# A change to a kernel

A Trainium2 kernel in raw Bass. Each change is traced through the code before it is run; then its result is given, and at the end why.

## The inputs

The reference program's inputs, by name, type and shape:

~~~text
x: float32 [2, 64, 64, 256]
L0_conv_Wq: float32 [256, 256]
L0_conv_Wk: float32 [256, 256]
L0_conv_Wv1: float32 [256, 256]
L0_conv_Wv2: float32 [256, 256]
L0_conv_Wo: float32 [256, 256]
L0_conv_ln_agg_g: float32 [256]
L0_conv_ln_agg_b: float32 [256]
L0_conv_W1: float32 [256, 512]
L0_conv_b1: float32 [512]
L0_conv_W2: float32 [512, 256]
L0_conv_b2: float32 [256]
L0_conv_ln_out_g: float32 [256]
L0_conv_ln_out_b: float32 [256]
L1_conv_mh_in_w: float32 [1160, 256]
L1_conv_mh_conv_w: float32 [640, 1, 4]
L1_conv_mh_conv_b: float32 [640]
L1_conv_mh_dt_bias: float32 [8]
L1_conv_mh_A_log: float32 [8]
L1_conv_mh_D: float32 [8]
L1_conv_mh_norm_w: float32 [512]
L1_conv_mh_out_w: float32 [256, 512]
L1_conv_mv_in_w: float32 [1160, 256]
L1_conv_mv_conv_w: float32 [640, 1, 4]
L1_conv_mv_conv_b: float32 [640]
L1_conv_mv_dt_bias: float32 [8]
L1_conv_mv_A_log: float32 [8]
L1_conv_mv_D: float32 [8]
L1_conv_mv_norm_w: float32 [512]
L1_conv_mv_out_w: float32 [256, 512]
L1_conv_fc_w: float32 [256, 1024]
L1_conv_fc_b: float32 [256]
~~~

## The kernel

This version passes the check below. Parts that the changes do not touch are left out, as marked.

~~~python
from contextlib import ExitStack
import concourse.bass as bass
from concourse import mybir
F32 = mybir.dt.float32
F32R = mybir.dt.float32r
ALU = mybir.AluOpType
ACT = mybir.ActivationFunctionType
AX_X = mybir.AxisListType.X
P = 128
BANK = 512
B, N, E = 2, 64, 256
H = 8
DK = E // H
PAIRS = H // 2
# ... lines 15 to 18 left out
STRIPS = 4
STRIP_D = DK // STRIPS
SPLIT = (("hi", "hi"), ("lo", "hi"), ("hi", "lo"))
EPS = 1e-5
SCALE = DK ** -0.5
# ... lines 24 to 45 left out
    eng.sem_inc(passed, 1)
class Tools:
    def __init__(self, nc, ctx, tag):
        self.nc, self.ctx, self.tag = nc, ctx, tag
    def sb(self, name, shape, dt=F32, side="left"):
        return self.ctx.enter_context(self.nc.sbuf_tensor(f"{self.tag}_{name}", shape, dt, side=side))
    def banks(self, n=8):
        return [self.ctx.enter_context(self.nc.psum_tensor(f"{self.tag}_bank{i}", [P, BANK], F32)) for i in range(n)]
    def sem(self, name):
        return self.nc.alloc_semaphore(name=f"{self.tag}_{name}")
class Chain:
    def __init__(self, eng, sem, base=0):
        self.eng, self.sem, self.base, self.n = eng, sem, base, 0
    def mark(self, ins):
        self.n += 1
        ins.then_inc(self.sem, 1)
    def value(self):
        return self.base + self.n
    def wait(self):
        self.eng.wait_ge(self.sem, self.value())
    def link(self, ins):
        self.mark(ins)
        self.wait()
def make_identity(pool, ident, sem):
    pool.memset(ident[:, :], 0.0).then_inc(sem, 1)
    pool.wait_ge(sem, 1)
    pool.affine_select(out=ident[:, :], in_=ident[:, :], compare_op=ALU.not_equal, fill=1.0, base=0,
                       pattern=[[-1, P]], channel_multiplier=1).then_inc(sem, 1)
class Head:
    def __init__(self, nc, ctx):
        t_ = Tools(nc, ctx, "mlp")
        self.wo, self.w1, self.w2 = (t_.sb(n, shape, side="right") for n, shape in
                                     (("wo", [P, KT, E]), ("w1", [P, KT, F]), ("w2", [P, FT, E])))
        self.b1 = t_.sb("b1", [P, FT], side="right")
        self.row = {n: t_.sb(n, [P, E], side="right") for n in ("g1", "be1", "b2", "g2", "be2")}
        self.att = [t_.sb(f"att{u}", [P, KT, CHUNK], side="right") for u in range(2)]
        self.xin = [t_.sb(f"xin{u}", [P, TT, E], side="right") for u in range(2)]
def block_attention(nc, x, W, qk_dram, v_dram, out_dram, raw, head):
    NB = 3
# ... lines 85 to 90 stand in the diff
    KL = 16
    JB = 4
    JK = 8
    NK = N // JK
    STEPS = N
    XN = TOK // CHUNK
    SUMS_BY_ACT = 8
    NX = 4
    TERMS = [(k, xn, wn) for k in range(KT) for xn, wn in SPLIT]
    with ExitStack() as ctx:
        t_ = Tools(nc, ctx, "att")
        sb, sem = t_.sb, t_.sem
        bank = t_.banks(NB)
        X_ = [ctx.enter_context(nc.psum_tensor(f"att_x{u}", [P, BANK], F32)) for u in range(2)]
        v2ps = ctx.enter_context(nc.psum_tensor("att_v2ps", [P, 3 * BANK], F32))
# ... lines 106 to 112 stand in the diff
            wqk = e_.sb("wqk", [P, 2, KT, E])
            wqk_ = {n: e_.sb(f"wqk_{n}", [P, 2, KT, E], F32R) for n in ("hi", "lo")}
            qk = [e_.sb(f"qk{u}", [P, 4, CHUNK]) for u in range(2)]
        att = [sb("att0", [P, B * N, N])]
        early = ExitStack()
        with early:
            e_ = Tools(nc, early, "att")
            vs = [e_.sb(f"vs{u}", [P, TT, 2 * E]) for u in range(2)]
            xin = [e_.sb(f"xin{u}", [P, TT, E]) for u in range(NX)]
            wv = e_.sb("wv", [P, KT, 2, E])
            wv_ = {n: e_.sb(f"wv_{n}", [P, KT, 2 * E], F32R) for n in ("hi", "lo")}
            xT = {n: [e_.sb(f"xT{u}_{n}", [P, KT, CHUNK], F32R) for u in range(2)] for n in ("hi", "lo")}
        att.append(sb("att1", [P, B * N, N]))
# ... lines 126 to 132 stand in the diff
        v1_loaded, v2_loaded = [sem(f"v1_loaded{u}") for u in range(2)], sem("v2_loaded")
        scored, s_copied, least_found = sem("scored"), sem("s_copied"), sem("least_found")
        summed = sem("summed")
        exped, inverted, normed = sem("exped"), sem("inverted"), sem("normed")
        turned, t_copied, t_by_dve = sem("turned"), sem("t_copied"), sem("t_by_dve")
        qk_w_loaded, v_w_loaded, w_split = sem("qk_w_loaded"), sem("v_w_loaded"), sem("w_split")
        x_loaded = [sem(f"x_loaded{u}") for u in range(NX)]
        transposed, xT_hi_ready, xT_lo_ready = sem("transposed"), sem("xT_hi_ready"), sem("xT_lo_ready")
        qk_done, v_done = sem("qk_done"), sem("v_done")
        qk_by, v_by = [[sem(f"{n}_by_{e}") for e in ("act", "dve")] for n in ("qk", "v")]
        qk_stored, v_stored = [[sem(f"{n}_stored{u}") for u in range(2)] for n in ("qk", "v")]
        v2_in_sb, v2_in_ps, v2_read = sem("v2_in_sb"), sem("v2_in_ps"), sem("v2_read")
        w_zeroed, w_built = sem("w_zeroed"), sem("w_built")
        av_by_dve, av_by_pool, i_done = sem("av_by_dve"), sem("av_by_pool"), sem("i_done")
        o_copied, o_stored = sem("o_copied"), [sem(f"o_stored{u}") for u in range(2)]
        head_loaded = sem("head_loaded")
        v1_dram = v_dram.rearrange("(b i l) (v r h d) -> v r b h l i d", b=B, i=N, v=2, r=PAIRS, h=2)[0]
        v2_dram = v_dram.rearrange("(b l j) (v r h d) -> v r b h l j d", b=B, l=N, v=2, r=PAIRS, h=2)[1]
        v2d = v2ps[:, 0:DD * N].rearrange("p (d j) -> p d j", d=DD)
        v2raw = v2in[:, :, :].rearrange("p j d -> p d j")
        part = [v2ps[:, u * BANK:(u + 1) * BANK] for u in range(3)]
        T_ = [[X_[0][:, :], X_[1][:, :]], part[1:3]]
        Q_ = [b[:, :] for b in bank] + part
        x_rows = x.rearrange("(g t p) c -> g p t c", t=TT, p=P)
        qk_out = qk_dram.rearrange("(m p) t -> p m t", p=P)
        v_out = v_dram.rearrange("(g t p) c -> g p t c", t=TT, p=P)
        mixed = out_dram.rearrange("(k p) t -> p k t", p=P)
        def att_copied(n):
            return 8 + n * (N // JB)
        def out_rows(c, e):
            pr, b = c // 2, c % 2
            lo, width = b * N * N + e * 2 * EB * N, 2 * EB * N
            return out_dram[pr * 2 * DK:(pr + 1) * 2 * DK, lo:lo + width]\
                .rearrange("(x d) (q r j) -> d r x q j", d=STRIP_D, q=EB, r=2)
        SCORES_AT = {v: range(4 * (v - 2), 4 * (v - 1)) for v in range(2, 6)}
        EXPS_BESIDE = {v: v - 6 for v in range(6, 14)}
        SUM_BESIDE = {v: v - 7 for v in range(7, 15)}
        TURN_BESIDE = {v: v - 8 for v in range(8, 16)}
        NC = PAIRS * B
        NE, STORED = N // 2 // EB, 16 * 2 * STRIP_D
        GROUPS_PER_STEP = [1, 2] * 5 + [1] + [0] * 53
        GROUPS = [range(sum(GROUPS_PER_STEP[:m]), sum(GROUPS_PER_STEP[:m + 1])) for m in range(STEPS)]
# ... lines 175 to 184 stand in the diff
        @block.sync
        def _(sp):
            def load_x(u):
                if u < 2 * XN:
                    need(sp, transposed, 2 * (u - NX) + 2)
                    sp.dma_start(xin[u % NX][:, :, :], x_rows[u % XN]).then_inc(x_loaded[u % NX], 16)
            def load_v2(c):
                for h2 in range(2):
                    sp.dma_start(v2in[h2 * N:(h2 + 1) * N, :, :], v2_dram[c // 2, c % 2, h2]).then_inc(v2_loaded, 16)
            def load_v1(c, half):
                for h2 in range(2):
                    sp.dma_start(v1[half][h2 * N:(h2 + 1) * N, :, :],
                                 v1_dram[c // 2, c % 2, h2][:, half * (N // 2):(half + 1) * (N // 2)])\
                        .then_inc(v1_loaded[half], 16)
            def store(c, e):
                last = c * (N // 2) + (e + 1) * EB == NC * (N // 2)
                for q0, q1 in ((0, EB // 2), (EB // 2, EB)) if last else ((0, EB),):
                    sp.wait_ge(o_copied, c * (N // 2) + e * EB + q1)
                    for d8 in range(STRIP_D // 2 if q1 - q0 < EB and q1 == EB else STRIP_D):
                        for r in range(2):
                            sp.dma_start(out_rows(c, e)[d8, r][:, q0:q1],
                                         ev[e % 2][r * STRIP_D + d8:P:16, q0:q1, d8 * N:(d8 + 1) * N])\
                                .then_inc(o_stored[e % 2], 16)
            load_x(0)
            for m, name in enumerate(("Wq", "Wk")):
                sp.dma_start(wqk[:, m], W[name].rearrange("(k p) n -> p k n", p=P)).then_inc(qk_w_loaded, 16)
            load_x(1)
            for m, name in enumerate(("Wv1", "Wv2")):
                sp.dma_start(wv[:, :, m], W[name].rearrange("(k p) n -> p k n", p=P)).then_inc(v_w_loaded, 16)
            for u in range(2, XN + 4):
                load_x(u)
            for v in range(4, 15):
                load_x(XN + v)
            for u in range(2):
                sp.wait_ge(v_stored[u], XN // 4 * 16)
            load_v2(0)
            for half in range(2):
                load_v1(0, half)
            load_x(XN + 15)
            for u in range(2):
                sp.wait_ge(v_stored[u], XN // 2 * 16)
            for c in range(NC):
                if c + 1 < NC:
                    sp.wait_ge(v2_in_sb, c + 1)
                    sp.wait_ge(v2_in_ps, 3 * c + 3)
                    load_v2(c + 1)
                for e in range(NE):
                    store(c, e)
                    if c + 1 < NC and e in (3, 6):
                        sp.wait_ge(w_built, (c * 8 + (4 if e == 3 else 8)) * 4)
                        load_v1(c + 1, 0 if e == 3 else 1)
            for u in range(2):
                sp.wait_ge(o_stored[u], STORED * (NC * NE // 2 + u))
# ... lines 238 to 243 stand in the diff
                                     v2.unsqueeze(1).broadcast_to((P, 2, d1 - d0, N)), ALU.mult)
        def wait_for_att(eng, t):
            if t == 0:
                eng.wait_ge(t_by_dve, N // JB // 2)
                eng.wait_ge(v_done, XN * TT)
            if t % STEPS == 0:
                eng.wait_ge(t_copied, att_copied(t // STEPS))
        @block.gpsimd
        def _(pool):
            for u in range(2):
                pool.memset(kb[u][:, :, :, :], 0.0).then_inc(kb_zeroed, 1)
            make_identity(pool, ident, ident_set)
            for u in range(2):
                pool.memset(w[u][:, :, :, :, :], 0.0).then_inc(w_zeroed, 1)
            def norm(n, k):
                pool.wait_ge(inverted, n * NK + k + 1)
                v = raw[:, k * JK:(k + 1) * JK, :, :]
                pool.tensor_tensor(v, v, rinv[:, k * JK:(k + 1) * JK, :].unsqueeze(3).broadcast_to((P, JK, 2, N)),
                                   ALU.mult).then_inc(normed, 1)
            for t in range(XN):
                for e in range(2):
                    pool.wait_ge(qk_by[e], 2 * t + 2)
                pool.dma_start(qk_out[:, :, t * CHUNK:(t + 1) * CHUNK], qk[t % 2][:, :, :]).then_inc(qk_stored[t % 2], 16)
            for v in range(XN):
                if v in SUM_BESIDE:
                    norm(0, SUM_BESIDE[v])
                for e in range(2):
                    pool.wait_ge(v_by[e], 2 * v + 2)
                pool.dma_start(v_out[v], vs[v % 2][:, :, :]).then_inc(v_stored[v % 2], 16)
            for t in range(PAIRS * STEPS):
                n, m = t // STEPS + 1, t % STEPS
                c = t // (N // 2)
                wait_for_att(pool, t)
# ... lines 277 to 285 stand in the diff
                if k == 0:
                    dve.wait_ge(s_copied, (n + 1) * NG)
                dve.tensor_reduce(least[:, k * JK:(k + 1) * JK, :], raw[:, k * JK:(k + 1) * JK, :, :], AX_X, ALU.min)\
                    .then_inc(least_found, 1)
            def invert(n, k):
                js = slice(k * JK, (k + 1) * JK)
                dve.wait_ge(exped, n * NK + k + 1)
                if n == 0 or k >= SUMS_BY_ACT:
                    dve.tensor_reduce(rsum[:, js, :], raw[:, js, :, :], AX_X, ALU.add).then_inc(summed, 1)
                    dve.wait_ge(summed, k + 1 if n == 0 else NK + (n - 1) * (NK - SUMS_BY_ACT) + k - SUMS_BY_ACT + 1)
                dve.reciprocal(rinv[:, js, :], rsum[:, js, :]).then_inc(inverted, 1)
            def copy_att(n, g):
                dve.wait_ge(turned, n * (N // JB) + g + 1)
                dve.tensor_copy(att[n % 2][:, :, g * JB:(g + 1) * JB],
                                X_[g % 2][:, :].rearrange("p (j m) -> p m j", j=JB)).then_inc(t_by_dve, 1)
            def split_w(n):
                src, loaded, parts = ((wqk[:, :, :, :], qk_w_loaded, wqk_),
                                      (wv[:, :, :, :].rearrange("p k v n -> p k (v n)"), v_w_loaded, wv_))[n]
                hi, lo = (parts[h][:] for h in ("hi", "lo"))
                dve.wait_ge(loaded, 32)
                dve.tensor_copy(hi, src).then_inc(w_split, 1)
                dve.wait_ge(w_split, 2 * n + 1)
                dve.tensor_tensor(lo, src, hi, ALU.subtract).then_inc(w_split, 1)
            def xT_lo(u):
                if u < 2 * XN:
                    for k in range(KT):
                        dve.wait_ge(xT_hi_ready, 2 * u + k + 1)
                        dve.tensor_tensor(xT["lo"][u % 2][:, k, :], T_[u // XN][k], xT["hi"][u % 2][:, k, :],
                                          ALU.subtract).then_inc(xT_lo_ready, 1)
            def evict_qk(t, m):
                if m == 1:
                    need(dve, qk_stored[t % 2], t // 2 * 16)
                dve.wait_ge(qk_done, 4 * t + m + 1)
                dve.tensor_copy(qk[t % 2][:, m, :], Q_[(4 * t + m) % 6]).then_inc(qk_by[1], 1)
            def evict_v(v, tile):
                if tile == 1:
                    need(dve, v_stored[v % 2], v // 2 * 16)
                dve.wait_ge(v_done, TT * v + tile + 1)
                dve.tensor_copy(vs[v % 2][:, tile, :], bank[(TT * v + tile) % NB][:, :]).then_inc(v_by[1], 1)
            split_w(0)
            xT_lo(0)
            for t in range(XN):
                evict_qk(t, 1)
                xT_lo(t + 1)
                evict_qk(t, 3)
                if t == 1:
                    split_w(1)
            for v in range(XN):
                if v in SUM_BESIDE:
                    invert(0, SUM_BESIDE[v])
                evict_v(v, 1)
                xT_lo(XN + v + 1)
                evict_v(v, 3)
                if v == 5:
                    least_of(0, 0)
                    least_of(0, 1)
                if v in EXPS_BESIDE and EXPS_BESIDE[v] + 2 < NK:
                    least_of(0, EXPS_BESIDE[v] + 2)
                if v in TURN_BESIDE:
                    copy_att(0, 2 * TURN_BESIDE[v] + 1)
            for t in range(PAIRS * STEPS):
                n, m = t // STEPS + 1, t % STEPS
                c, first, last = t // (N // 2), t % (N // 2) == 0, t % (N // 2) == N // 2 - 1
                wait_for_att(dve, t)
                need(dve, i_done, t - 1)
                if first or last:
                    for i, (lo, hi) in enumerate(PIECES):
                        if first:
                            dve.wait_ge(v2_in_ps, NP * c + i + 1)
                        ins = product(dve, t, v2d[:, lo:hi], lo, hi)
                        if last and i + 1 < NP:
# ... lines 357 to 363 stand in the diff
                    invert(n, INVERT_AT[m])
        @block.tensor
        def _(pe):
            pe.wait_ge(ident_set, 2)
            qv = q[:, :].rearrange("p (i l) -> p l i", l=N)
            def scores(n, g):
                c = g * LB // KL
                if g == 0:
                    pe.wait_ge(q_loaded, n * 128 + 128)
                if g * LB % KL == 0:
                    pe.wait_ge(k_loaded[c % 2], (n * (N // KL // 2) + c // 2) * 64 + 64)
                if g < 2 and n == 0:
                    pe.wait_ge(xT_lo_ready, 2 * XN)
                elif g < 2:
                    pe.wait_ge(t_copied, att_copied(n - 1) + g - 1)
                else:
                    pe.wait_ge(s_copied, n * NG + g - 1)
                for l4 in range(LB):
                    for b in range(B):
                        r = slice(b * 64, (b + 1) * 64)
                        mm = pe.matmul(X_[g % 2][r, l4 * P:(l4 + 1) * P], qv[r, g * LB + l4, :],
# ... lines 385 to 392 stand in the diff
                    mm = pe.transpose(X_[g % 2][:, j * P:(j + 1) * P],
                                      raw[:, g * JB + j].rearrange("p h l -> p (h l)"), ident[:, :])
                mm.then_inc(turned, 1)
            def rows(c, step):
                t = c * (N // 2) + step
                k, i0 = step * 2 // WB, step * 2 % WB
                if i0 == 0:
                    pe.wait_ge(w_built, (c * 8 + k + 1) * 4)
                need(pe, o_copied, t - NB + 1)
# ... lines 402 to 408 stand in the diff
                                       w[k % 2][:, i0 // 2, r, s, :],
                                       av[t % 2][:, r, s * STRIP_D:(s + 1) * STRIP_D, :], start=(r == 0), stop=(r == 1))
                mm.then_inc(i_done, 1)
            def turn_x(u):
                if u < 2 * XN:
                    pe.wait_ge(x_loaded[u % NX], u // NX * 16 + 16)
                    if u == XN:
                        for e in range(2):
                            pe.wait_ge(qk_by[e], 2 * XN - 2)
                    else:
                        need(pe, xT_lo_ready, 2 * u)
                    for k in range(KT):
                        for tile in range(TT):
                            mm = pe.transpose(T_[u // XN][k][:, tile * P:(tile + 1) * P],
                                              xin[u % NX][:, tile, k * P:(k + 1) * P], ident[:, :])
                        mm.then_inc(transposed, 1)
            def project_qk(t, m):
                r = 4 * t + m - 6
                if m == 0:
                    pe.wait_ge(xT_lo_ready, 2 * t + 2)
                if r >= 0:
                    pe.wait_ge(qk_by[r % 2], r // 2 + 1)
                for i, (k, xn, wn) in enumerate(TERMS):
                    mm = pe.matmul(Q_[(4 * t + m) % 6], wqk_[wn][:, m // 2, k, (m % 2) * P:(m % 2 + 1) * P],
                                   xT[xn][t % 2][:, k, :], start=(i == 0), stop=(i == len(TERMS) - 1))
                mm.then_inc(qk_done, 1)
            def project_v(v, tile):
                r = TT * v + tile - NB
                if tile == 0:
                    pe.wait_ge(xT_lo_ready, 2 * (XN + v) + 2)
                if v == 0:
                    pe.wait_ge(w_split, 4)
                    for e in range(2):
                        pe.wait_ge(qk_by[e], 2 * XN)
                if r >= 0:
                    pe.wait_ge(v_by[r % 2], r // 2 + 1)
                for i, (k, xn, wn) in enumerate(TERMS):
                    mm = pe.matmul(bank[(TT * v + tile) % NB][:, :], xT[xn][v % 2][:, k, tile * P:(tile + 1) * P],
                                   wv_[wn][:, k, :], start=(i == 0), stop=(i == len(TERMS) - 1))
# ... lines 448 to 465 left out
            for t in range(PAIRS * STEPS):
                n, m = t // STEPS + 1, t % STEPS
# ... lines 468 to 471 left out
                if n < PAIRS:
                    for g in GROUPS[m]:
                        scores(n, g)
                if n < PAIRS and m in TURN_AT:
                    turn(n, TURN_AT[m])
        @block.scalar
        def _(act):
            act.wait_ge(w_zeroed, 2)
            act.wait_ge(kb_zeroed, 2)
            def load_q(n, piece):
                need(act, scored, n * NG)
                b, cols = piece % B, N * N // 4
                lo = piece // B * cols
                act.dma_start(q[b * 64:(b + 1) * 64, lo:lo + cols],
                              qk_dram[n * 64:(n + 1) * 64, b * N * N + lo:b * N * N + lo + cols]).then_inc(q_loaded, 16)
            def load_k_part(n, c, b):
                need(act, scored, n * NG + (c - 1) * (KL // LB))
                for h2 in range(2):
                    lo = (2 * b + h2) * DK
                    src = qk_dram[E + n * 64 + h2 * DK:E + n * 64 + (h2 + 1) * DK,
                                  b * N * N + c * KL * N:b * N * N + (c + 1) * KL * N]
                    act.dma_start(kb[c % 2][lo:lo + DK, h2, :, :], src.rearrange("p (l j) -> p l j", l=KL))\
                        .then_inc(k_loaded[c % 2], 16)
            def load_k(n, c):
                for b in range(B):
                    load_k_part(n, c, b)
            def copy_scores(n, g):
                if g == 0:
                    need(act, turned, n * (N // JB))
                act.wait_ge(scored, n * NG + g + 1)
                act.activation(raw[:, :, :, g * LB:(g + 1) * LB],
                               X_[g % 2][:, :].rearrange("p (l h j) -> p j h l", l=LB, h=2), ACT.Copy, scale=-SCALE)\
                    .then_inc(s_copied, 1)
                c = g * LB // KL
                if g * LB % KL == KL - LB and c < 2:
                    load_k(n, c + 2)
            def exps(n, j0, j1):
                for j in range(j0, j1):
                    if j % JK == 0:
                        act.wait_ge(least_found, n * NK + j // JK + 1)
                    for h in range(2):
                        a = raw[:, j, h, :]
                        if n == 0 or j >= SUMS_BY_ACT * JK:
                            ins = act.activation(a, a, ACT.Exp, scale=-1.0, bias=least[:, j, h:h + 1])
                        else:
                            ins = act.activation(a, a, ACT.Exp, scale=-1.0, bias=least[:, j, h:h + 1],
# ... lines 518 to 523 stand in the diff
                    for u in range(2):
                        act.wait_ge(v_stored[u], XN // 2 * 16)
                act.activation(att[n % 2][:, :, g * JB:(g + 1) * JB],
                               X_[g % 2][:, :].rearrange("p (j m) -> p m j", j=JB), ACT.Copy).then_inc(t_copied, 1)
# ... lines 528 to 534 stand in the diff
                elif i + 1 < NP:
                    act.wait_ge(v2_read, (NP - 1) * (c - 1) + i + 1)
                else:
                    act.wait_ge(av_by_dve, c * (N // 2))
                lo, hi = PIECES[i]
                act.activation(v2d[:, lo:hi], v2raw[:, lo:hi], ACT.Copy).then_inc(v2_in_ps, 1)
            def build(c, k):
                half = k // 4
                if k % 4 == 0:
                    act.wait_ge(v1_loaded[half], c * 32 + 32)
                need(act, i_done, (c * 8 + k - 1) * WB // 2)
                for h2 in range(2):
                    r = slice(h2 * N, (h2 + 1) * N)
                    v = v1[half][r, (k % 4) * WB:(k % 4 + 1) * WB, :].rearrange("p (q i) (s d) -> p q i s d", i=2, s=STRIPS)
                    for i in range(2):
                        to = h2 * 16 + i * STRIP_D
                        act.activation(w[k % 2][r, :, i, :, to:to + STRIP_D], v[:, :, i], ACT.Copy).then_inc(w_built, 1)
            def evict(c, step):
                t, e = c * (N // 2) + step, step // EB
                if step % EB == 0:
                    need(act, o_stored[e % 2], (c * (NE // 2) + e // 2) * STORED)
                act.wait_ge(i_done, t + 1)
                act.activation(ev[e % 2][:, step % EB, :], bank[t % NB][:, :], ACT.Copy).then_inc(o_copied, 1)
                k = step * 2 // WB
                if step * 2 % WB == 0 and k < 7:
                    build(c, k + 1)
                if step * 2 % WB == 0 and k == 7 and c + 1 < NC:
                    build(c + 1, 0)
            def xT_hi(u):
                if u < 2 * XN:
                    if 2 <= u < XN + 2:
                        act.wait_ge(qk_done, 4 * (u - 1))
                    elif u >= XN + 2:
                        act.wait_ge(v_done, TT * (u - XN - 1))
                    for k in range(KT):
                        act.wait_ge(transposed, 2 * u + k + 1)
                        act.activation(xT["hi"][u % 2][:, k, :], T_[u // XN][k], ACT.Copy).then_inc(xT_hi_ready, 1)
            def evict_qk(t, m):
                if m == 0:
                    need(act, qk_stored[t % 2], t // 2 * 16)
                act.wait_ge(qk_done, 4 * t + m + 1)
                act.activation(qk[t % 2][:, m, :], Q_[(4 * t + m) % 6], ACT.Copy).then_inc(qk_by[0], 1)
            def evict_v(v, tile):
# ... lines 578 to 580 left out
                act.activation(vs[v % 2][:, tile, :], bank[(TT * v + tile) % NB][:, :], ACT.Copy).then_inc(v_by[0], 1)
            def load_head(i):
                if i == 0:
                    act.wait_ge(turned, PAIRS * (N // JB))
# ... lines 585 to 600 left out
            def store_last():
                act.wait_ge(o_copied, NC * (N // 2))
                for d8 in range(STRIP_D // 2, STRIP_D):
                    for r in range(2):
                        act.dma_start(out_rows(NC - 1, NE - 1)[d8, r][:, EB // 2:],
                                      ev[1][r * STRIP_D + d8:P:16, EB // 2:, d8 * N:(d8 + 1) * N]).then_inc(o_stored[1], 16)
# ... lines 607 to 611 left out
            for v in range(XN):
# ... lines 613 to 621 left out
                        act.wait_ge(qk_stored[u], XN // 2 * 16)
                    for piece in range(4):
                        load_q(0, piece)
                if v == 1:
                    load_k(0, 0)
                if 6 <= v < 14:
                    load_q(1, v - 6)
                if v >= 14:
                    load_k_part(1, 0, v - 14)
                if v in EXPS_BESIDE:
                    exps(0, EXPS_BESIDE[v] * JK, EXPS_BESIDE[v] * JK + JK // 2)
                evict_v(v, 2)
                if v == 0:
                    for piece in range(4, 8):
                        load_q(0, piece)
                if v == 1:
                    load_k(0, 1)
                if v >= 14:
                    load_k_part(1, 1, v - 14)
                if v in SCORES_AT:
                    for g in SCORES_AT[v][2:]:
                        copy_scores(0, g)
                if v in EXPS_BESIDE:
                    exps(0, EXPS_BESIDE[v] * JK + JK // 2, EXPS_BESIDE[v] * JK + JK)
            turn_v2_of_pool(0)
            for i in range(NP):
                turn_v2(0, i)
            build(0, 0)
            for t in range(PAIRS * STEPS):
                n, m = t // STEPS + 1, t % STEPS
                c, step = t // (N // 2), t % (N // 2)
                evict(c, step)
                if c + 1 < NC and step == N // 2 - 5:
                    turn_v2_of_pool(c + 1)
                if c + 1 < NC and step == N // 2 - 2:
                    for i in range(NP):
                        turn_v2(c + 1, i)
                if n < PAIRS:
                    for g in GROUPS[m]:
# ... lines 661 to 666 stand in the diff
                    load_head(m - HEAD_FROM)
                if n + 1 < PAIRS and m in Q_AT:
                    load_q(n + 1, Q_AT.index(m))
                if n + 1 < PAIRS and m in K_AT:
                    load_k(n + 1, K_AT.index(m))
            store_last()
class Carried:
    def __init__(self, nc, ctx):
        t_ = Tools(nc, ctx, "dt")
        n = TOK // P
        self.win_hi = [t_.sb(f"win_hi{d}", [P, KT, DT0], F32R) for d in range(2)]
        self.win_lo = [t_.sb(f"win_lo{d}", [P, KT, DT0], F32R) for d in range(2)]
        self.raw = [t_.sb(f"raw{d}", [P, n, NH]) for d in range(2)]
        self.dt = [t_.sb(f"dt{d}", [P, n, NH]) for d in range(2)]
        self.step = {s: t_.sb("dt_" + s, [P, n, NH]) for s in ("x", "e", "u", "d", "lnu", "r")}
        self.wf = [{v: t_.sb(f"wf{d}_{v}", [P, CT, E], F32R) for v in ("hi", "lo")} for d in range(2)]
        self.xT_hi, self.xT_lo = (t_.sb(f"xT_{v}", [P, KT, CHUNK], F32R) for v in ("hi", "lo"))
        self.dtb, self.nega = [[t_.sb(f"{v}{d}", [P, NH]) for d in range(2)] for v in ("dtb", "nega")]
def per_head(v, n):
    return v[:, :].unsqueeze(1).broadcast_to((P, n, NH))
def block_mlp(nc, x, attn_dram, x1, mamba, carried, head):
    with ExitStack() as ctx:
        t_ = Tools(nc, ctx, "mlp")
        sb, sem = t_.sb, t_.sem
        bank = t_.banks()
        WO_, HID_, OUT_ = bank[0:2], bank[2:6], bank[6:8]
        ORDER = (2, 3, 0, 1)
        HN = TOK // P // 2
        ident = sb("ident", [P, P])
        wo, w1, w2, b1, row, att, xin = head.wo, head.w1, head.w2, head.b1, head.row, head.att, head.xin
        eps = sb("eps", [P, 1])
        h = [sb(f"h{u}", [P, TT, E]) for u in range(2)]
        hb = [sb(f"hb{u}", [P, TT, E]) for u in range(2)]
        hT = {n: [sb(f"hT{u}_{n}", [P, KT, CHUNK], F32R) for u in range(2)] for n in ("hi", "lo")}
        w1_ = {n: sb(f"w1_{n}", [P, KT, F], F32R) for n in ("hi", "lo")}
        hid = sb("hid", [P, FT, CHUNK])
        o = [sb(f"o{u}", [P, TT, E]) for u in range(2)]
        stats = [sb(f"stats{n}", [P, TT, 6]) for n in range(2)]
        mv = [sb(f"mv{n}", [P, TT, 2]) for n in range(2)]
# ... lines 706 to 713 left out
        raw, dt, step_, dtb, nega = carried.raw, carried.dt, carried.step, carried.dtb, carried.nega
# ... lines 715 to 906 left out
        def _(act):
# ... lines 908 to 911 left out
            def copy_hT(c, u):
                for k in range(KT):
                    act.wait_ge(h_turned, 2 * c + k + 1)
                    act.activation(hT["hi"][u][:, k, :], WO_[k][:, :], ACT.Copy).then_inc(hT_hi_ready, 1)
            def copy_x1T(c):
# ... lines 917 to 921 left out
                for k in range(KT):
                    act.wait_ge(x1_turned, 2 * c + k + 1)
                    act.activation(x1T[:, k, :], HID_[k][:, :], ACT.Copy).then_inc(x1T_copied, 1)
            def copy_rows(c):
# ... lines 926 to 929 left out
                act.activation(raw_rows[:, :], HID_[0][:, 0:P], ACT.Copy).then_inc(rows_copied, 1)
            def copy_raw(c):
# ... lines 932 to 934 left out
                for d in range(2):
                    act.activation(raw[d][:, c * TT:(c + 1) * TT, :],
                                   HID_[1][:, 0:P].rearrange("p (t h) -> p t h", t=TT)[:, :, d * NH:(d + 1) * NH],
                                   ACT.Copy).then_inc(raw_copied, 1)
# ... lines 939 to 951 left out
            for c in range(NCHUNK):
# ... lines 953 to 961 left out
                if c == 11:
                    act.wait_ge(x_ready, 1)
                    act.activation(step_["e"][:, 0:HN, :], step_["e"][:, 0:HN, :], ACT.Exp, scale=-1.0).then_inc(e_ready, 1)
                if c == 13:
# ... lines 966 to 968 left out
                    act.activation(step_["r"][:, 0:HN, :], step_["lnu"][:, 0:HN, :], ACT.Exp, scale=-1.0)\
                        .then_inc(r_ready, 1)
            for c in (NCHUNK - 2, NCHUNK - 1):
# ... lines 972 to 974 left out
                if c == NCHUNK - 2:
                    act.wait_ge(fold_w_loaded, 16 * 6)
                    for d in range(2):
                        act.wait_ge(folded, d + 1)
                        for m in range(CT):
                            act.activation(carried.wf[d]["hi"][:, m, :], FOLD_[d][m // 2][:, (m % 2) * E:(m % 2 + 1) * E],
                                           ACT.Copy, scale=normw[d][:, m:m + 1]).then_inc(wf_hi_ready, 1)
# ... lines 982 to 984 left out
        def _(dve):
            def wide(v):
                return v[:, :].unsqueeze(1).broadcast_to((P, TT, E))
            def layer_norm(n, c, chain, v, out, gain, bias, done):
                for t in range(TT):
                    ins = dve.bn_stats(stats[n][:, t, :], v[:, t, :])
                chain.mark(ins)
                need_apart(dve, passed, (f_chain if n == 0 else b_chain, chain.value()))
                for t in range(TT):
                    ins = dve.bn_aggr(mv[n][:, t, :], stats[n][:, t, :])
                ins.then_inc(moments[n], 1)
# ... lines 996 to 998 left out
                for t in range(TT):
                    ins = dve.tensor_scalar(out[:, t, :], v[:, t, :], mv[n][:, t, 0:1], rstd[n][:, t:t + 1],
                                            ALU.subtract, ALU.mult)
                chain.link(ins)
# ... lines 1003 to 1037 left out
            def softplus(c):
                s = {n: v[:, 0:HN, :] for n, v in step_.items()}
# ... lines 1040 to 1047 left out
                if c == 10:
                    dve.wait_ge(raw_copied, NCHUNK)
                    dve.tensor_tensor(s["x"], raw[0][:, 0:HN, :], per_head(dtb[0], HN), ALU.add).then_inc(dt_chain, 1)
# ... lines 1051 to 1086 left out
def block_mamba(nc, W2, x1, out, prev, carried, dt_dram):
    with ExitStack() as ctx:
        t_ = Tools(nc, ctx, "mb")
        sb, sem = t_.sb, t_.sem
# ... lines 1091 to 1107 left out
        raw, dtt, step_of_dt, dtb, nega = carried.raw, carried.dt, carried.step, carried.dtb, carried.nega
# ... lines 1109 to 1122 left out
        S = sb("S", [P, PAIR, NH * L])
# ... lines 1124 to 1181 left out
        def _(sp):
# ... lines 1183 to 1229 left out
            sp.dma_start(dt_dram[2].rearrange("(n p) h -> p n h", p=P), raw[1][:, :, :]).then_inc(raw_stored, 16)
            for k in range(ALL + 1):
# ... lines 1232 to 1242 left out
                if k == 2:
                    sp.wait_ge(raw_stored, 16)
                    for b in range(B):
                        for q in range(2):
                            for t in range(2):
                                dst = raw[1][q * L:(q + 1) * L].rearrange("p (c b t) h -> p c b t h", b=B, t=2)
# ... lines 1249 to 1308 left out
        def _(pe):
# ... lines 1310 to 1330 left out
            def group(c, i):
# ... lines 1332 to 1339 left out
                elif 0 < m < CT:
# ... lines 1341 to 1346 left out
            def turn_x(c):
                pe.wait_ge(x_silued, CT * c + CT)
                for p in range(PAIR):
                    if p == 0:
                        pe.wait_ge(conv_done, GR * c + 4)
                    elif p == 1:
# ... lines 1353 to 1356 left out
                    elif p == 2:
# ... lines 1358 to 1371 left out
            def y_products(c):
                pe.wait_ge(skip_added, PAIR * c + PAIR)
                pe.wait_ge(xtok_copied, PAIR * c + PAIR)
                for half in range(2):
                    if half == 1:
                        need(pe, y_read, 4 * c)
                    for q in range(2):
# ... lines 1379 to 1381 left out
                        for hp in range(2):
                            for p in range(PAIR):
                                for h2 in range(2):
                                    h = 4 * half + 2 * hp + h2
                                    col = (hp * PAIR + p) * L
                                    mm = pe.matmul((YA_, YB_)[half][q][h2 * HD:(h2 + 1) * HD, col:col + L],
# ... lines 1388 to 1446 left out
        def _(act):
            def copy_x1(c):
                need(act, proj_done, NG * c)
                for k in range(KT):
                    act.wait_ge(turned, 2 * (c - 1) + k + 1)
                    act.activation(xT_hi[:, k, :], X1T_(c)[k][:, :], ACT.Copy).then_inc(xT_copied, 1)
            def seed(c, j):
                m = XORDER[j]
                act.wait_ge(proj_done, NG * c + X_GROUP[j] + 1)
                act.activation(cv[:, m, :], PR_[j % 2][:, :], ACT.Copy, scale=cw[way(c)][:, m, TAPS - 1:TAPS])\
# ... lines 1457 to 1471 left out
            def copy_xtok(c):
                need(act, y_done, 4 * c)
                for p in range(PAIR):
                    act.wait_ge(xtok_done, PAIR * c + p + 1)
                    act.activation(xtok[:, p, :], PR_[XTOK_BANK[p]][:, :], ACT.Copy).then_inc(xtok_copied, 1)
            def y_hi(c):
                need(act, out_done, TT * c)
                act.wait_ge(y_read, 4 * c + 4)
                act.activation(y_["hi"][:, 2:4, :], y[:, 2:4, :], ACT.Copy).then_inc(y_hi_ready[1], 1)
# ... lines 1481 to 1484 left out
            def exp_negative(n):
                _, n0, n1, _ = PARTS[n]
                act.wait_ge(x_ready, n + 1)
                act.activation(step_of_dt["e"][:, n0:n1, :], step_of_dt["e"][:, n0:n1, :], ACT.Exp, scale=-1.0)\
                    .then_inc(e_ready, 1)
            def log_and_inverse(n):
# ... lines 1491 to 1494 left out
                act.activation(step_of_dt["r"][:, n0:n1, :], step_of_dt["lnu"][:, n0:n1, :], ACT.Exp, scale=-1.0)\
# ... lines 1496 to 1500 left out
            def copy_dAT(n, b):
# ... lines 1502 to 1505 left out
                act.activation(dAT[:, 0:g, :], b[:, 0:g * P].rearrange("p (g n) -> p g n", g=g), ACT.Copy)\
                    .then_inc(dAT_ready, 1)
            act.wait_ge(first_turned, 1)
            act.activation(dAT[:, 0:2, :], G_[:, 0:2 * P].rearrange("p (g n) -> p g n", g=2), ACT.Copy)\
# ... lines 1510 to 1554 left out
        def _(dve):
# ... lines 1556 to 1558 left out
            def parts_of(n):
                d, n0, n1, _ = PARTS[n]
                return d, n1 - n0, {name: t[:, n0:n1, :] for name, t in step_of_dt.items()}, slice(n0, n1)
            def add_bias(n):
# ... lines 1563 to 1565 left out
                dve.tensor_tensor(s["x"], raw[d][:, r, :], per_head(dtb[d], count), ALU.add).then_inc(dt_chain, 1)
# ... lines 1567 to 1760 left out
def build(nc, T, out):
# ... lines 1762 to 1768 left out
    W = {d: {n[3:]: a for n, a in T.items() if n.startswith(d + "_")} for d in ("mh", "mv")}
# ... lines 1770 to 1773 left out
    with ExitStack() as ctx:
        with ExitStack() as head_ctx:
            with ExitStack() as raw_ctx:
                raw = Tools(nc, raw_ctx, "att").sb("raw", [P, N, 2, N], side="right")
            head = Head(nc, head_ctx)
            with nc.cleanup_on_exit():
                block_attention(nc, T["x"], T, qk, v, mixed, raw, head)
# ... lines 1781 to 1784 left out
def kernel(**inputs):
# ... lines 1786 to 1788 left out
    a = {k: np.asarray(v) for k, v in inputs.items()}
    def col(v):
        return np.ascontiguousarray(v.reshape(-1, P).T)
    def rows_of_mixed(w):
        return np.ascontiguousarray(w.reshape(PAIRS, 2, STRIPS, STRIP_D, E).transpose(0, 2, 1, 3, 4).reshape(E, E))
# ... lines 1794 to 1809 left out
    T = {n: nc.dram_tensor("in_" + n, v.shape, mybir.dt.from_np(v.dtype), kind="ExternalInput").ap()
         for n, v in arrays.items()}
    out = nc.dram_tensor("out", (TOK, E), F32, kind="ExternalOutput").ap()
    build(nc, T, out)
    r = run_bass_kernel_spmd(nc, [{"in_" + n: v for n, v in arrays.items()}], core_ids=[0])
    return r.results[0]["out"].reshape(B, N, N, E)
~~~

## The check

Each version is built for the chip and then run in the instruction-level simulator with its race detector on. The run must end, and the outputs must be finite and agree with the reference within bounds. A version can fail by a data race, a semaphore race, a deadlock, NaN or inf, wrong values, a read of memory that it has not written, or a refusal by the build. The simulator fills memory that was never written with NaN and refuses most reads of bytes that still belong to an earlier tile. The race detector takes semaphore waits and drains, with what follows from them, as order. Queue order serves between TensorE's matmuls and transposes, except in the row-tile case below; on another engine it does not order a compute instruction's write after an earlier compute instruction's read, whatever the distance. It also counts as data races, when nothing orders them, two engines on one PSUM bank and 32-partition quadrant, reads included; two matmuls from different row tiles of one tiling mode into one bank and quadrant; and two Pool instructions in which different Q7 cores both read or both write the same 16 partitions, the cores being counted from each operand's start partition. A wait on an engine's compute instruction covers its earlier compute instructions. Most reads of SBUF or PSUM bytes last written under another tensor's name are refused, padding included.

## Change 1, to the kernel above

~~~diff
--- before.py
+++ after.py
@@ -85,6 +85,7 @@
     WB = 8
     EB = 4
     DD = 22
+    DP = 11
     M = 32
     LB = 4
     NG = N // LB
@@ -106,7 +107,8 @@
         ident = sb("ident", [P, P])
         q = sb("q", [P, N * N])
         kb = [sb(f"kb{u}", [P, 2, KL, N]) for u in range(2)]
-        least, rsum, rinv = sb("least", [P, N, 2]), sb("rsum", [P, N, 2]), sb("rinv", [P, N, 2])
+        least, rsum = sb("least", [P, N, 2]), sb("rsum", [P, N, 2])
+        rinv = rsum
         early = ExitStack()
         with early:
             e_ = Tools(nc, early, "att")
@@ -126,7 +128,7 @@
         av = [sb(f"av{u}", [P, 2, DK, N]) for u in range(2)]
         ev = [sb(f"ev{u}", [P, EB, BANK]) for u in range(2)]
         v1, v2in = [sb(f"v1_{u}", [P, N // 2, DK]) for u in range(2)], sb("v2in", [P, N, DK])
-        v2sb = [sb(f"v2sb{u}", [P, DK - DD, N]) for u in range(2)]
+        v2sb = [sb(f"v2sb{u}", [P, DP, N]) for u in range(2)]
         w = [sb(f"w{u}", [P, WB // 2, 2, STRIPS, M]) for u in range(2)]
         ident_set, kb_zeroed, q_loaded = sem("ident_set"), sem("kb_zeroed"), sem("q_loaded")
         k_loaded = [sem(f"k_loaded{u}") for u in range(2)]
@@ -175,10 +177,10 @@
         PER_STEP = [0] * 13 + [2, 1] * 7 + [1, 1, 1, 0, 0, 1] + [2, 2, 1] * 10
         EXPS = [(min(N, sum(PER_STEP[:m])), min(N, sum(PER_STEP[:m + 1]))) for m in range(STEPS)]
         exp_step = [next(m for m in range(STEPS) if EXPS[m][1] > j) for j in range(N)]
-        LEAST_AT = {exp_step[k * JK] - 1: k for k in range(NK)}
+        LEAST_AT = {exp_step[k * JK] - (2 if exp_step[k * JK] % (N // 2) == 0 else 1): k for k in range(NK)}
         INVERT_AT = {exp_step[k * JK + JK - 1] + 2: k for k in range(NK)}
-        NORM_AT = {m + 1: k for m, k in INVERT_AT.items()}
-        TURN_AT = {m + 1 + h: 2 * k + h for m, k in NORM_AT.items() for h in range(2)}
+        NORM_AT = {m + 1 + h: (k, h) for m, k in INVERT_AT.items() for h in range(4 if k < NK - 1 else 2)}
+        TURN_AT = {m + 3 + 2 * h if k < NK - 1 else m + 2 + h: 2 * k + h for m, k in INVERT_AT.items() for h in range(2)}
         HEAD, HEAD_FROM = 13, 14
         Q_AT, K_AT = (18, 21, 24, 27, 35, 38, 41, 44), (47, 50)
         block = ctx.enter_context(nc.Block())
@@ -238,6 +240,17 @@
             sp.wait_ge(head_loaded, 16 * HEAD)
         PIECES = [(lo, min(lo + BANK // N, DD)) for lo in range(0, DD, BANK // N)]
         NP = len(PIECES)
+        def d_of_dve(t):
+            m = t % STEPS
+            if t // STEPS + 1 < PAIRS and m in LEAST_AT:
+                return DD - 1
+            if t // STEPS + 1 < PAIRS and (m - 1 in LEAST_AT or m - 2 in LEAST_AT) and m % (N // 2) not in (0, N // 2 - 1):
+                return DD - 1
+            return DD
+        def d_of_pool(t):
+            return DK
+        def v2_from(c):
+            return DK - DP
         def product(eng, t, v2, d0, d1):
             a = att[t // STEPS % 2][:, t % STEPS * 2:t % STEPS * 2 + 2, :]
             return eng.tensor_tensor(av[t % 2][:, :, d0:d1, :], a.unsqueeze(2).broadcast_to((P, 2, d1 - d0, N)),
@@ -277,9 +290,8 @@
                 if t % (N // 2) == 0:
                     pool.wait_ge(v2_in_sb, c + 1)
                 need(pool, i_done, t - 1)
-                product(pool, t, v2sb[c % 2][:, :, :], DD, DK).then_inc(av_by_pool, 1)
-                if n < PAIRS and m in NORM_AT:
-                    norm(n, NORM_AT[m])
+                d0, d1 = d_of_dve(t), d_of_pool(t)
+                product(pool, t, v2sb[c % 2][:, d0 - v2_from(c):d1 - v2_from(c), :], d0, d1).then_inc(av_by_pool, 1)
         @block.vector
         def _(dve):
             def least_of(n, k):
@@ -357,7 +369,7 @@
                             ins.then_inc(v2_read, 1)
                     ins.then_inc(av_by_dve, 1)
                 else:
-                    product(dve, t, v2d, 0, DD).then_inc(av_by_dve, 1)
+                    product(dve, t, v2d[:, 0:d_of_dve(t)], 0, d_of_dve(t)).then_inc(av_by_dve, 1)
                 if n < PAIRS and m in LEAST_AT:
                     least_of(n, LEAST_AT[m])
                 if n < PAIRS and m in INVERT_AT:
@@ -385,8 +397,10 @@
                                        kb[c % 2][r, :, (g * LB + l4) % KL, :], start=True, stop=True)
                 mm.then_inc(scored, 1)
             def turn(n, g):
-                if g % 2 == 0:
-                    pe.wait_ge(normed, n * NK + g // 2 + 1)
+                if n > 0:
+                    pe.wait_ge(normed, NK + (n - 1) * (N // JB) + g + 1)
+                elif g % 2 == 0:
+                    pe.wait_ge(normed, g // 2 + 1)
                 if g >= 2:
                     pe.wait_ge(*((t_copied, t_by_dve)[g % 2], g // 2) if n == 0 else (t_copied, att_copied(n - 1) + g - 1))
                 for j in range(JB):
@@ -402,7 +416,7 @@
                 for s in range(STRIPS):
                     if s == 0:
                         pe.wait_ge(av_by_dve, t + 1)
-                    if s == DD // STRIP_D:
+                    if s == (DD - 2) // STRIP_D:
                         pe.wait_ge(av_by_pool, t + 1)
                     for r in (0, 1):
                         mm = pe.matmul(bank[t % NB][s * M:(s + 1) * M, :],
@@ -518,6 +532,15 @@
                                                  accum_out=rsum[:, j, h:h + 1])
                     if j % JK == JK - 1:
                         ins.then_inc(exped, 1)
+            def norm(n, k, h):
+                size = 2 if k < NK - 1 else JB
+                if h == 0:
+                    act.wait_ge(inverted, n * NK + k + 1)
+                for j in range(k * JK + h * size, k * JK + (h + 1) * size):
+                    for h2 in range(2):
+                        ins = act.activation(raw[:, j, h2, :], raw[:, j, h2, :], ACT.Copy, scale=rinv[:, j, h2:h2 + 1])
+                if (h + 1) * size % JB == 0:
+                    ins.then_inc(normed, 1)
             def copy_att(n, g):
                 act.wait_ge(turned, n * (N // JB) + g + 1)
                 if n == 1 and g == 0:
@@ -528,7 +551,7 @@
             def turn_v2_of_pool(c):
                 act.wait_ge(v2_loaded, c * 32 + 32)
                 need(act, av_by_pool, (c - 1) * (N // 2))
-                act.activation(v2sb[c % 2][:, :, :], v2raw[:, DD:], ACT.Copy).then_inc(v2_in_sb, 1)
+                act.activation(v2sb[c % 2][:, :, :], v2raw[:, v2_from(c):v2_from(c) + DP], ACT.Copy).then_inc(v2_in_sb, 1)
             def turn_v2(c, i):
                 if c == 0:
                     act.wait_ge(xT_lo_ready, 4 * XN)
@@ -661,6 +684,8 @@
                         copy_scores(n, g)
                 if n < PAIRS and m in TURN_AT:
                     copy_att(n, TURN_AT[m])
+                if n < PAIRS and m in NORM_AT:
+                    norm(n, *NORM_AT[m])
                 if n < PAIRS:
                     exps(n, *EXPS[m])
                 if n == PAIRS and 0 <= m - HEAD_FROM < HEAD:
~~~

### Trace

1. The hunks in order.
   - `DP = 11` is a new constant.
   - `rinv = rsum` drops one [P, 64, 2] tensor and makes the reciprocal in place.
   - `v2sb` goes from 10 to 11 rows of d.
   - `LEAST_AT`, `NORM_AT`, `TURN_AT` get new steps.
   - `d_of_dve`, `d_of_pool`, `v2_from` are new, giving a split of `av` that varies with t.
   - Pool: the product takes `d0:d1`, and its `norm` for n >= 1 goes.
   - DVE: the middle product takes `0:d_of_dve(t)`.
   - PE: `turn` has a new threshold on `normed`; `rows` waits for Pool at `(DD - 2) // STRIP_D`.
   - ACT: a new `norm(n, k, h)`, called between `copy_att` and `exps`; `turn_v2_of_pool` copies from `v2_from(c)`.

2. Space. `rinv` took 64*2*4 = 512 B. `v2sb` grows by 64*4 = 256 B twice, 512 B. The net is zero, and everything allocated between the two slides down together by 512 B. Lifetimes that overlay in the second `early`: its printed tensors end well before `av` ends (att1 32768 + av 32768 = 65536 B against 61440 B, taking TT = 4, KT = 2, CHUNK = 512), so `v2sb` and `w` do not lie on them. This closes.

3. Step tables. Running sums of `PER_STEP`: 2 after step 13, 8 after 17, 9 after 18, 17 after 23, 24 after 29, 25 after 32, 32 after 36, 34 after 37, 40 after 41, 42 after 42, 49 after 46, 57 after 51, 64 after 55.
   - First rows of k (j = 0, 8, ..., 56): 13, 18, 23, 32, 37, 42, 46, 51. `LEAST_AT` is 12, 17, 22, 30, 36, 41, 45, 50; only 32 takes the "- 2".
   - Last rows: 17, 23, 29, 36, 41, 46, 51, 55. `INVERT_AT` is 19, 25, 31, 38, 43, 48, 53, 57.
   - `NORM_AT`: 20-23, 26-29, 32-35, 39-42, 44-47, 49-52, 54-57, 58-59. No key repeats.
   - `TURN_AT`: 22, 24, 28, 30, 34, 36, 41, 43, 46, 48, 51, 53, 56, 58, 59, 60. No key repeats, so no g is lost.

4. Do `normed` counts match? `if (h + 1) * size % JB == 0`: for k < 7, size 2, increments at h = 1 and 3; for k = 7, size 4, at h = 0 and 1. That is 16 per n. `turn` waits `NK + (n - 1) * (N // JB) + g + 1`: n = 1, g = 0 needs 9, met by rows 0-3 of k 0; n = 2, g = 5 needs 30, met by k 2, h = 3, rows 20-23; n = 3, g = 15 needs 56 = 8 + 48, the total. The rows are also right: k = 7 covers 56-59 and 60-63.

5. Is `normed` a semaphore race, with Pool adding 8 and ACT the rest? ACT's first increment needs `inverted` 9, hence `exped` 9, hence `least_found` 9, hence all `s_copied` of n = 1, where ACT did `need(act, turned, n * (N // JB))`. PE has passed all its n = 0 waits by then, and each of Pool's 8 was awaited. The increments are ordered.

6. In-place `rsum`. For n = 0 DVE reduces, waits on `summed`, then `dve.reciprocal(rinv..., rsum...)` over the same view. For n >= 1 `SUMS_BY_ACT` is 8 = NK, so every sum comes from `accum_out=rsum[:, j, h:h + 1]`, and DVE waits on `exped`. Can the next n's `accum_out` overwrite a reciprocal still being read? The queue alone would not order that ACT write after the ACT read. The chain does: the `norm` read ends in `normed`, PE's `turn` waits on it, `turned` follows, and ACT waits for `turned` n * 16 before the scores of the next n, which precede its exps. For n = 1 the reader is Pool and the same chain holds.

7. The added ACT instruction. `activation(raw, raw, ACT.Copy, scale=rinv[:, j, h2:h2 + 1])` has a [P, 1] scale; the Trainium skill's ScalarE page gives scale as an immediate or a per-partition pointer, for every function. Its scale is written by DVE, and `act.wait_ge(inverted, n * NK + k + 1)` at h == 0 stands before all four pieces. Its `raw` rows were last written by ACT's own exps; that goes `exped`, DVE, `inverted`, ACT, so the read-after-write is covered by semaphores too. PE reads after `normed`, whose carrier covers the earlier rows.

8. The varying split. Could DVE and Pool both write d = 21, or neither? Both use `d_of_dve(t)`, except that the first and last steps of a c use `PIECES`, which always reach 22. Those steps are m = 0, 31, 32, 63. None is in `LEAST_AT`; 31 and 32 follow 30, but `m % (N // 2) not in (0, N // 2 - 1)` returns 22. So DVE writes 0..20 and Pool 21..31, or 0..21 and 22..31, on every t.
   At t = 12, d0 = 21: `v2sb` slice 0:11 against 11 rows. At t = 0, d0 = 22: slice 1:11 against 10. ACT fills all 11 rows from d = 21 to 31 before `v2_in_sb`.

9. d = 21 of `av[t % 2]` changes writer between t - 2 and t. Pool waits `need(pool, i_done, t - 1)`, DVE the same, and PE raised that after waiting for both engines. In `rows`, 20 // 8 = 2, the strip 16..23 that holds d = 21, so the wait on Pool precedes its read. Closed.

10. Deadlock at the change of c. ACT at step 30 runs `turn_v2(c + 1, i)`, which waits for DVE's step 31 (`v2_read`, and `av_by_dve` of 32 per c). Does DVE need ACT's step 30 or later before that? Its step 30 does `least_of` for k = 3, with no ACT wait; its step 31 product needs `i_done` for rows through 29, which need `o_copied` through step 27. `invert` k 2 at 31 comes after the product, and its `exped` comes from ACT step 29. PE's turns up to 28 need ACT's step 27.
    At 62: DVE's step 63 needs rows through 61, and PE's turn at 60 needs ACT's norm at 59 and copies up to the one at 58. No cycle. The lines placing `rows` in PE's loop are left out, but the printed turns ask only for earlier ACT steps.

11. Within other steps: ACT's norm at 20 waits for DVE's 19; DVE's 19 waits for ACT's exps of 17. PE's turn at 59 needs the norm of 58, and at 60 that of 59; ACT's `copy_att` at 60 comes after both. The last copy is at 60, before t = 64 asks for `att_copied`.

12. Removed Pool `norm`: its wait on `inverted` also vanishes. Pool's remaining reads are `att`, guarded by `wait_for_att`, and `v2sb`, guarded by `v2_in_sb`; overwriting `v2sb` waits on `av_by_pool`. Nothing leaned on the removed wait.

13. Weighing. Every count, split and chain closes. The riskiest new access is the `accum_out` write into the tensor that ACT's scales read; `need(act, turned, n * (N // JB))` closes it. The forecast is a pass, with the residue in the lines left out.

Verdict before the run: it passes the check (chance of passing: 88 in 100).

### Result

The version passed the check. It also gave the right result on a Trainium2 chip.

## Why change 1 passed

A near version failed with a data race:

~~~text
RaceCondition: Single-core race (core 0)
WRITE(att_raw) without proper synchronization with prior op WRITE(att_w1) which is Activation instruction #333, but this WRITE is only synchronized with Activation instructions through #328.
Prior Instruction I-8617 : ACT Activation out=[dt.float32@att_w1_set+65688:[[1024, 64], [256, 4], [32, 4], [1, 8]]] in=[dt.float32@att_v1_0_set+65824:[[1024, 64], [64, 4], [1, 32]], 0, 1, 0] func=ActivationFunctionType.Copy  update:S[att_w_built]++1
[cut]
~~~

From that version to this one (the hunks that bear on the fault; 3 others are left out):

~~~diff
--- before.py
+++ after.py
@@ -86,5 +86,5 @@
     EB = 4
     DD = 22
-    DD_LEAST = 20
+    DP = 11
     M = 32
     LB = 4
@@ -108,5 +108,6 @@
         q = sb("q", [P, N * N])
         kb = [sb(f"kb{u}", [P, 2, KL, N]) for u in range(2)]
-        least, rsum, rinv = sb("least", [P, N, 2]), sb("rsum", [P, N, 2]), sb("rinv", [P, N, 2])
+        least, rsum = sb("least", [P, N, 2]), sb("rsum", [P, N, 2])
+        rinv = rsum
         early = ExitStack()
         with early:
@@ -128,5 +129,5 @@
         ev = [sb(f"ev{u}", [P, EB, BANK]) for u in range(2)]
         v1, v2in = [sb(f"v1_{u}", [P, N // 2, DK]) for u in range(2)], sb("v2in", [P, N, DK])
-        v2sb = [sb(f"v2sb{u}", [P, DK - DD_LEAST, N]) for u in range(2)]
+        v2sb = [sb(f"v2sb{u}", [P, DP, N]) for u in range(2)]
         w = [sb(f"w{u}", [P, WB // 2, 2, STRIPS, M]) for u in range(2)]
         ident_set, kb_zeroed, q_loaded = sem("ident_set"), sem("kb_zeroed"), sem("q_loaded")
@@ -243,10 +244,12 @@
             m = t % STEPS
             if t // STEPS + 1 < PAIRS and m in LEAST_AT:
-                return DD_LEAST
-            if t // STEPS + 1 < PAIRS and m - 1 in LEAST_AT and m % (N // 2):
+                return DD - 1
+            if t // STEPS + 1 < PAIRS and (m - 1 in LEAST_AT or m - 2 in LEAST_AT) and m % (N // 2) not in (0, N // 2 - 1):
                 return DD - 1
             return DD
         def d_of_pool(t):
             return DK
+        def v2_from(c):
+            return DK - DP
         def product(eng, t, v2, d0, d1):
             a = att[t // STEPS % 2][:, t % STEPS * 2:t % STEPS * 2 + 2, :]
~~~

The place where this could most easily have broken is the end of the left-side tensors in SBUF. `raw` is taken with `side="right"` inside `raw_ctx`. That block closes before `head = Head(nc, head_ctx)`, so the builder regards those bytes as free: `head`, also on the right, is placed after that, and a left tensor may take what `head` leaves of them, while `block_attention` still uses `raw`. `w` is the last large left tensor, so any growth before it, outside the two `early` blocks, pushes `w1` toward `raw`.

In the near version `v2sb` had DK - 20 = 12 rows, 3072 B each, and `rinv` kept its own 512 B. That is 1024 B more than the kernel before the change. Its message names a write to `att_raw` against a write to `att_w1`, two names that meet only if their bytes overlap. The unnamed writer of `raw` is likely ACT itself. Instruction #333 reads `v1_0` and writes `w1`, which fits `build` with k = 1.

This version has 11 rows, 2816 B each (+512 B for both), and `rinv = rsum` (-512 B). `w1` ends where it ended in the passing kernel. The lines that keep it right are `DP = 11` and `rinv = rsum`. `d_of_dve` never goes below 21, so 11 rows suffice.

The rule, that overlapping writes off TensorE need order by semaphore waits or drains, comes from the message and the check's text. How much of the bytes of `raw` `head` covers, and so where the builder itself would refuse a left tensor, depends on `F`, which is not printed.

The trace in hindsight. Step 2 decided it: its net-zero sum is right and is what keeps `w1` off `raw`. It checked overlap only with the second `early` block and never with `raw`, whose `raw_ctx` has closed, so the real risk was closed by arithmetic without being named.

Step 10 is false in "need `o_copied` through step 27": row 29 needs value 29 - 3 + 1 = 27, which is evictions 0 to 26. Step 12 is false in "Pool's remaining reads are `att`" and `v2sb`: `norm(0, SUM_BESIDE[v])` remains and reads `raw` and `rinv`.

The result settles the doubt in step 10 about the left-out placement of `rows`, and the in-place `rsum` of step 6, in the simulator. The right result on the chip was one reported outcome.

To carry over. When a change resizes left-side tensors while a right-side tensor is used after its allocation context has closed, add up the bytes up to the last left tensor and compare its end with that tensor, since the builder may raise no refusal there.
